# A change to a kernel

A Trainium2 kernel in raw Bass. Each change is traced through the code before it is run; then its result is given, and at the end why.

## The inputs

From the reference program:

~~~python
kernel_name = 'mk_vit_tower_cls_d2_tok_img1024_r4_d69e80'
~~~

The reference program's inputs, by name, type and shape:

~~~text
x: float32 [8, 512, 256, 4]
cls_tok: float32 [1, 1, 256]
L0_tok_weight: float32 [256, 4]
L0_tok_weighted_sum: float32 [256, 256]
L0_attn_sf_w: float32 [256, 256]
L0_attn_sf_b: float32 [256]
L0_attn_mask: float32 [256, 256]
L0_attn_wq: float32 [256, 256]
L0_attn_bq: float32 [256]
L0_attn_wk: float32 [256, 256]
L0_attn_bk: float32 [256]
L0_attn_wv: float32 [256, 256]
L0_attn_bv: float32 [256]
L0_attn_wo: float32 [256, 256]
L0_attn_bo: float32 [256]
L0_attn_ff1_w: float32 [1024, 256]
L0_attn_ff1_b: float32 [1024]
L0_attn_ff2_w: float32 [256, 1024]
L0_attn_ff2_b: float32 [256]
L0_attn_g1: float32 [256]
L0_attn_b1: float32 [256]
L0_attn_g2: float32 [256]
L0_attn_b2: float32 [256]
L0_attn_g3: float32 [256]
L0_attn_b3: float32 [256]
L0_ffn_w_gate: float32 [704, 256]
L0_ffn_w_up: float32 [704, 256]
L0_ffn_w_down: float32 [256, 704]
L1_attn_w_in: float32 [1024, 256]
L1_attn_b_in: float32 [1024]
L1_attn_w_conv: float32 [512, 1, 4]
L1_attn_b_conv: float32 [512]
L1_attn_w_xproj: float32 [32, 512]
L1_attn_w_dt: float32 [16, 512]
L1_attn_b_dt: float32 [16]
L1_attn_w_out: float32 [256, 512]
L1_ffn_W_qkv: float32 [256, 768]
L1_ffn_b_qkv: float32 [768]
L1_ffn_W_gate: float32 [256, 8]
L1_ffn_b_gate: float32 [8]
L1_ffn_W_experts: float32 [8, 256, 256]
L1_ffn_b_experts: float32 [8, 256]
~~~

## The kernel

This version passes the check below. Parts that the changes do not touch are left out, as marked.

~~~python
import concourse.bass as bass
from concourse import mybir
from contextlib import ExitStack
import numpy as np
FP32 = mybir.dt.float32
BF16 = mybir.dt.bfloat16
U32 = mybir.dt.uint32
ALU = mybir.AluOpType
ACT = mybir.ActivationFunctionType
AX = mybir.AxisListType.X
P = 128
B, S, D, DP1 = 8, 512, 256, 4
KD = D // P
NH, HD = 16, 16
# ... lines 15 to 19 left out
TB = S // P
# ... lines 21 to 47 left out
    def __init__(self, eng, sem, base=0):
        self.eng, self.sem, self.base, self.n = eng, sem, base, 0
# ... lines 50 to 63 left out
    def sem(self, name):
        self.used.append(self.nc.alloc_semaphore(f"{self.name}_{name}"))
        return self.used[-1]
# ... lines 67 to 74 left out
def col(env, name, k=0):
    a, n = COLS[name]
    return env.cols[:, a + k:a + k + 1]
class Ahead:
    def __init__(self, region, sem):
        self.region, self.sem, self.at, self.loads = region, sem, 0, []
# ... lines 81 to 94 left out
    def row(self, src):
# ... lines 96 to 110 left out
def pass_constants(nc, env, io):
    a = Area(nc, "const")
    with a.ctx:
# ... lines 114 to 117 left out
        def _(sp):
# ... lines 119 to 123 left out
            blank = env.o[:, 0:2, :].rearrange("p a d -> p (a d)")
            flat = io["diag_parts"].rearrange("c b a x -> (c b a x)").rearrange("(p x) -> p x", p=P)
            sp.dma_start(flat, blank.bitcast(BF16)[:, 0:flat.shape[1]]).then_inc(env.s_blank, 16)
            flat = io["diag"].rearrange("b a x -> (b a x)").rearrange("(p x) -> p x", p=P)
            sp.dma_start(flat, blank[:, 0:flat.shape[1]]).then_inc(env.s_blank, 16)
# ... lines 129 to 292 left out
        self.nc, self.env = nc, env
# ... lines 294 to 301 left out
        nc, env = self.nc, self.env
# ... lines 303 to 309 left out
        nc, env = self.nc, self.env
# ... lines 311 to 325 left out
HALF = NH // 2
# ... lines 327 to 330 left out
def load_stacks(sp, io, m, b, qs, ks, sem, runs=RUNS):
    for at, n in runs:
        rows = slice(0, 2 * HD * n, 2) if at == 0 else slice(2 * HD * (at - 3) + 1, 2 * HD * (at - 3 + n), 2)
        for dst, slot in ((qs, 0), (ks, SLOTS - n)):
            src = io["qk_parts"][m, slot:slot + n, :, bass.ds(1 + TB * b, TB), :].rearrange("c (d h) n t -> (c d) h (n t)", d=HD)
            sp.dma_start(dst[rows, :, :], src).then_inc(sem, 16)
STACKS = 16 * 2 * len(RUNS)
def pass_qkv(nc, env, io):
    a = Area(nc, "qkv")
    ps = env.ps
    with a.ctx:
# ... lines 342 to 365 left out
        def _(sp):
# ... lines 367 to 388 left out
            def class_value_rows():
                sp.wait_ge(env.s_blank, 32)
# ... lines 391 to 513 left out
        def _(pool):
# ... lines 515 to 518 left out
            def class_value():
                ch = Chain(pool, c_v0)
                row = v[0:1, 0, :, :].rearrange("p h d -> p (h d)")
                pool.wait_ge(s_va, 1)
                pool.sem_inc(s_took, 1)
                ch.link(nc.gpsimd.tensor_copy(v0p[:, 0, :], row))
                pool.sem_inc(s_took, 1)
                ch.link(nc.gpsimd.tensor_tensor(v0r[:, :], row, v0p[:, 0, :], ALU.subtract))
# ... lines 527 to 611 left out
class Half:
# ... lines 613 to 616 left out
    def load_stacks(self, sp, io, b, runs=RUNS):
        load_stacks(sp, io, self.n, b, self.qs, self.ks, self.s_stacks, runs)
    def load_values(self, sp, io, b):
        at, f = self.n * HALF * (HD + 1), HALF * (HD + 1)
        sp.dma_start(self.v[:, :, :], io["v_all"][bass.ds(1 + TB * b, TB), :, at:at + f].rearrange("n p f -> p n f"))\
            .then_inc(self.s_values, 16)
class Causal:
# ... lines 624 to 634 left out
    def load_class_values(self, sp, io, runs):
        for at, n in runs:
            for c in range(n):
                for half in range(2):
                    row = NH * (at + c) + HALF * half
                    sp.dma_start(self.vb[row:row + HALF, half, :],
# ... lines 641 to 648 left out
def pass_causal(nc, env, io):
# ... lines 650 to 652 left out
    with a.ctx:
# ... lines 654 to 671 left out
        def weighed(j, kt):
            at = kt * S - kt * (kt - 1) // 2 * P
            return w[:, j, at:at + S - kt * P]
# ... lines 675 to 690 left out
        def _(pe):
# ... lines 692 to 697 left out
            def scores(b, g, kt):
                q = STEPS * b + TB * g + kt
                half, hh = g // 2, HG * (g % 2)
                if kt == 0 and g % 2 == 0:
                    pe.wait_ge(s_stacks[half], STACKS * (b + 1))
                for j in range(HG):
                    last_q, last_j = divmod(HG * q + j - len(BANKS), HG)
                    past(pe, s_p[last_j] if last_j % 2 else s_relu[last_j], last_q + 1)
                    nc.tensor.matmul(ps[:, bank_of(q, j), kt * P:S], halves[half].ks[:, hh + j, kt * P:(kt + 1) * P],
                                     halves[half].qs[:, hh + j, kt * P:S], start=True, stop=True).then_inc(s_sc[j], 1)
# ... lines 708 to 716 left out
            def values(b, g, kt):
                q = STEPS * b + TB * g + kt
                half, hh = g // 2, HG * (g % 2)
                bank = 4 + g % 2
                for j in range(HG):
                    pe.wait_ge(s_p[j], q + 1)
                    last = nc.tensor.matmul(ps[2 * HD * j:2 * HD * j + HD + 1, bank, kt * P:S],
                                            halves[half].v[:, kt, (hh + j) * (HD + 1):(hh + j + 1) * (HD + 1)],
                                            weighed(j, kt), start=False, stop=(kt == TB - 1),
# ... lines 726 to 753 left out
        def _(act):
            def weigh(b, g, kt):
                q = STEPS * b + TB * g + kt
                for j in (0, 2):
                    act.wait_ge(s_sc[j], q + 1)
                    past(act, s_pv, q - TB + 1)
                    nc.scalar.activation(weighed(j, kt), ps[:, bank_of(q, j), kt * P:S], ACT.Relu).then_inc(s_relu[j], 1)
# ... lines 761 to 774 left out
        def _(pool):
            pool.wait_ge(s_const, CONSTS)
            for b in range(0, B):
                for g in range(NG):
                    for kt in range(TB):
                        for j in (0, 2):
                            pool.wait_ge(s_relu[j], STEPS * b + TB * g + kt + 1)
                            nc.gpsimd.tensor_tensor(weighed(j, kt)[:, 0:P], weighed(j, kt)[:, 0:P], causal[:, 0:P],
                                                    ALU.mult).then_inc(s_p[j], 1)
        @block.vector
        def _(dve):
# ... lines 786 to 795 left out
            def weigh(b, g, kt):
                q = STEPS * b + TB * g + kt
                for j in (1, 3):
                    dve.wait_ge(s_sc[j], q + 1)
                    past(dve, s_pv, q - TB + 1)
                    nc.vector.scalar_tensor_tensor(weighed(j, kt), ps[:, bank_of(q, j), kt * P:S], 0.0,
                                                   causal[:, 0:S - kt * P], ALU.max, ALU.mult).then_inc(s_p[j], 1)
# ... lines 803 to 863 left out
    for q, sem in zip(rows, done):
# ... lines 865 to 889 left out
    for q, sem in zip(rows, masked):
# ... lines 891 to 893 left out
    for q, (sem, value) in zip(rows, gaps):
        dve.wait_ge(sem, value)
        q.ch.did(nc.vector.scalar_tensor_tensor(q.val, q.gap, MAGIC, q.val, ALU.add, ALU.add))
    for q, sem in zip(rows, done):
# ... lines 898 to 900 left out
def pass_mlp(nc, env, io):
# ... lines 902 to 905 left out
    with a.ctx:
# ... lines 907 to 1020 left out
        def _(dve):
# ... lines 1022 to 1039 left out
            def round_weights(n):
                if isinstance(n, int) and n == 0:
                    fp4.wait(dve)
                piece = fp4.region[:, bass.ds(PIECE * n, PIECE)]
# ... lines 1044 to 1063 left out
def pass_fp4(nc, env, io):
# ... lines 1065 to 1068 left out
    with a.ctx:
# ... lines 1070 to 1090 left out
        s_wT, s_wc, s_blank = (a.sem(n) for n in ("wT", "wc", "blank"))
# ... lines 1092 to 1098 left out
        def _(sp):
            env.ahead["ssm"].start(sp)
            env.ahead["scan"].start(sp)
            sp.wait_ge(s_blank, 1)
            runs = io["sorted"].rearrange("(p n c) d -> p n (c d)", p=P, c=BLANK)
            n = runs.shape[1] // 3
            zero = env.x[:, 0:BLANK, :].rearrange("p (a c) d -> p a (c d)", a=1)
            for i in range(3):
                sp.dma_start(runs[:, i * n:(i + 1) * n, :], zero.to_broadcast([P, n, BLANK * D])).then_inc(env.s_blank_z, 16)
# ... lines 1108 to 1246 left out
        def _(dve):
            nc.vector.memset(env.x[:, 0:BLANK, :], 0.0).then_inc(s_blank, 1)
# ... lines 1249 to 1284 left out
            for s in range(NT - 3, NT):
                row = (row_h(s, s % 2),)
                normalize_blocks(nc, row, (s_hm,))
                if s < NT - 1:
                    product(s + 1, (s + 1) % 2)
                snap_blocks(dve, nc, row, ((s_hg, s + 1),), (s_hr,))
# ... lines 1291 to 1293 left out
SEQ = 1 + S
# ... lines 1295 to 1474 left out
            def convolve(b):
                n = b + 1
                w = width(b)
                for m in range(MI):
                    ch = Chain(dve, c_dve, 4 + (DC - 1) * (MI * (n - 1) + m)) if w == S else None
                    dve.wait_ge(s_xb, MI * n + m + 1)
                    past(dve, s_xs, MI * (n - 1) + m + 1)
                    wc = [col(env, "w_conv", DC * m + j) for j in range(DC)]
                    if w == B:
                        nc.vector.tensor_scalar(cv[:, m, 0:w], xb[:, m, H:H + w], wc[DC - 1], None, ALU.mult).then_inc(s_cv, 1)
                        continue
                    ch.link(nc.vector.tensor_scalar(cv[:, m, :], xb[:, m, 0:S], wc[0], None, ALU.mult))
                    for j in range(1, DC):
                        ins = nc.vector.scalar_tensor_tensor(cv[:, m, :], xb[:, m, j:j + S], wc[j], cv[:, m, :],
                                                             ALU.mult, ALU.add)
                        if j < DC - 1:
                            ch.link(ins)
                        else:
                            ins.then_inc(s_cv, 1)
            nc.vector.memset(xb[:, :, 0:H - 1], 0.0)
            norm(-1)
            convolve(-1)
            ch = Chain(dve, c_dve)
            for m in range(MI):
                ch.did(nc.vector.tensor_copy(xb[:, m, H - 1:H], xb[:, m, H:H + 1]))
            ch.wait()
            dve.sem_inc(s_xb0, 1)
            norm(0)
            with dve.Fori(1, B) as b:
                norm(b)
                convolve(b - 1)
            convolve(B - 1)
CAP = (NT + 1) * P
NSLOT = 2 * NT + E - 1
ROWS = E * CAP + NSLOT * P
ROUTE = E + E + NT + E * E + NSLOT
GC = E + 2 * NH
BLANK = 5
# ... lines 1513 to 1518 stand in the diff
    T_Z, V, CN, GT = 0, 2, 3, 5
# ... lines 1520 to 1526 stand in the diff
        scan = env.ahead["scan"]
        b_dt, w_out, group = scan.b_dt, scan.w_out, scan.group
        pre = env.ahead["moe"]
        wqk, wv, wg, we, b_g, b_v, route = pre.wqk, pre.wv, pre.wg, pre.we, pre.b_g, pre.b_v, pre.route
        pos, gates = env.pos, env.gates
        base, iota, steps, upto, number = (route[:, i:i + n] for i, n in
                                           ((0, E), (E, E), (2 * E, NT), (2 * E + NT, E * E), (2 * E + NT + E * E, NSLOT)))
        flat_o, flat_x = (x.rearrange("p n d -> p (n d)") for x in (env.o[:, :, :], env.x[:, :, :]))
        t = flat_o[:, 0:8 * SEQ].rearrange("p (n t) -> p n t", n=8)
        ys = flat_o[:, 6 * S * 2:6 * S * 2 + SEQ]
        x = env.planes
        w_b = flat_x[:, 6 * S * 2:6 * S * 2 + B * D].rearrange("p (b d) -> p b d", b=B)
        y0 = a.sb("y0", [P, P])
        bias_q = a.sb("bias_q", [P, KD])
        kq = a.sb("kq", [P, KD, 2, B, NH])
        wgc = a.sb("wgc", [P, KD, B, GC])
        bias_c = a.sb("bias_c", [P, B, GC])
        z = a.sb("zn", [P, NZ, D])
        zT = a.sb("zT", [P, 4, D])
        rest = a.sb("rest", [P, 2, QK_W])
        parts = a.sb("parts", [P, NQ, 2, SLOTS, P], BF16)
        v = a.sb("v", [P, NV, NH, HD + 1])
        lg0 = a.sb("lg0", [P, E])
        top = a.sb("top", [P, NT, E])
        ex = a.sb("ex", [P, NT, E])
        total = a.sb("total", [P, NT])
        share = a.sb("share", [P, NT])
        which = a.sb("which", [P, E], U32)
        chosen = a.sb("chosen", [P, 3, 2, E], BF16)
        place = a.sb("place", [P, 2, E])
        place_f = a.sb("place_f", [P, 2])
        tri = a.sb("tri", [P, 2, P], BF16)
        start = a.sb("start", [1, 3, E], BF16)
        one = a.sb("one", [1, P], BF16)
        full = a.sb("full", [1, E, NT])
        blocks = a.sb("blocks", [1, 3, E])
        order = a.sb("order", [1, E, E])
        room = env.heads.room
        after = room.rearrange("p a t -> p (a t)")[0:1, 0:2 * NSLOT * E].rearrange("p (n j e) -> p n j e", n=2, e=E)
        slot_f = a.sb("slot_f", [1, 3, NSLOT])
        slot_row = a.sb("slot_row", [1, NSLOT], U32)
        slot_e = a.sb("slot_e", [1, NSLOT], U32)
        b_rep = a.sb("b_rep", [P, E, D])
        zs_6 = a.sb("zs", [P, NS, D])
        zs = [zs_6[:, i, :] for i in range(NS)] + [zT[:, i, :] for i in range(NY - NS)]
        y = [z[:, i, :] for i in range(NY)]
        staged = zs_6.rearrange("p n d -> p (n d)")
        wT = staged[:, 0:8 * P].rearrange("p (w k i) -> p w k i", w=2, k=KD)
        b_qk = staged[:, 8 * P:12 * P].rearrange("p (n q) -> p n q", n=4)
        zsT = room[:, 2, :].rearrange("p (n d) -> p n d", n=2)
        w_now = room[:, 0:2, :].rearrange("p n (k d) -> p n k d", k=KD)
        st = a.sb("st", [P, 2, 2, 6])
        mv = a.sb("mv", [P, 2, 2, 2])
        rs = a.sb("rs", [P, 2, 2])
        ve = a.sb("ve", [P, 2, 2])
        nm = a.sb("nm", [P, 2, 2])
        no = a.sb("no", [P, 1])
        warm = a.sb("warm", [P, 1])
        bias_4 = a.sb("bias_4", [P, 4])
        s_u, s_e, s_l, s_m, s_a, s_ys, s_y0, s_h0, s_mm, s_h, c_dve = (
            a.sem(n) for n in ("u", "e", "l", "m", "a", "ysc", "y0s", "h0", "mm", "h", "c_dve"))
        s_fold, s_kq, s_kq0, s_in, s_wT, s_wTs, s_M, s_wg, s_bc, s_q0 = (
            a.sem(n) for n in ("fold", "kqs", "kq0", "in", "wTp", "wTs", "M", "wgs", "bcs", "q0"))
        s_stat, s_rs, s_z, c_ln, c_rs = (a.sem(n) for n in ("stat", "rss", "zs_", "c_ln", "c_rs"))
        s_T, s_zT, s_g, s_mx, s_ex, s_qk, s_v, s_p0, s_rest, s_p1, s_p2, s_va = (
# ... lines 1592 to 1598 stand in the diff
        U, ABS, EX, LN1, DEL, M, AA, AABS = range(8)
        BX, HS = U, ABS
        def live(s):
            return 0 <= s < NT
        def members(p):
            return (0,) if p < 0 else (2 * p + 1, 2 * p + 2)
        def pair_of(s):
            return (s - 1) // 2
        def part_at(u, c, n):
            return parts[:, u, n % 2, c if n < 2 else SLOTS - 1 - c, :]
        def bias_of(n):
            return bias_q[:, n:n + 1] if n < 2 else col(env, "bk1", n - 2)
        @block.sync
        def _(sp):
            sp.dma_start(b_rep[:, :, :].rearrange("p e d -> p (e d)"),
                         io["b_experts"].rearrange("e d -> (e d)").rearrange("(a n) -> a n", a=1).to_broadcast([P, E * D]))\
                .then_inc(s_in, 16)
            def values_out(s):
                sp.wait_ge(s_va, s + 1)
                sp.dma_start(io["v_all"][s], v[:, s % NV, :, :].rearrange("p h d -> p (h d)")).then_inc(s_vout[s % NV], 16)
            def parts_out(s):
                u = (s - 1) % NQ
                sp.wait_ge(s_p2, s)
                sp.dma_start(io["qk_parts"][:, :, :, s, :].rearrange("m j p t -> p (m j) t"),
                             parts[:, u, :, :, :].rearrange("p m j t -> p (m j) t")).then_inc(s_out[u], 16)
            values_out(0)
            for s in range(1, NT - 2):
                values_out(s)
                parts_out(s)
                if s == 12:
                    sp.wait_ge(s_ys, 2)
                    for w in range(NQ):
                        sp.wait_ge(s_out[w], 16 * 2)
                    for w in range(NV):
                        sp.wait_ge(s_vout[w], 16 * 2)
                    env.heads.load_class(sp, io)
                if s >= 12 and s % 4 == 0 and s < 28:
                    env.heads.load_piece(sp, io, 0, 0, 0, (s - 12) // 4)
            sp.wait_ge(s_slots, 1)
            for i in range(NZ):
                sp.wait_ge(s_scat[i], 32 * ((NT - i + NZ - 1) // NZ))
            sp.wait_ge(s_wTs, 2)
            for j in range(NSLOT):
                if j == NS:
                    for s in (NT - 2, NT - 1):
                        values_out(s)
                        parts_out(s)
                    sp.wait_ge(s_qk, NT - 1)
                    sp.wait_ge(s_v, NT)
                row = sp.value_load(slot_row[0:1, j:j + 1], min_val=0, max_val=ROWS - P)
                past(sp, s_dT, j - NY + 1)
                sp.dma_start(zs[j % NY], io["sorted"][bass.ds(row, P), :]).then_inc(s_zs[j % NY], 16)
# ... lines 1651 to 1658 stand in the diff
                sp.wait_ge(s_vout[w], 16 * ((NT + NV - 1 - w) // NV))
        @block.tensor
        def _(pe):
            pe.wait_ge(s_fold, 1)
            nc.tensor.matmul(ps[:, CN, 0:E], one[:, :], start[:, 0, :], start=True, stop=False, skip_group_check=True)
            nc.tensor.matmul(ps[:, GT, 64:64 + 2 * E], one[:, :], start[:, 1:3, :].rearrange("p n e -> p (n e)"),
                             start=True, stop=True, skip_group_check=True)
            for w in range(2):
                for k in range(KD):
                    for i in range(KD):
                        last = nc.tensor.transpose(ps[:, (6, 7)[w], (KD * k + i) * P:(KD * k + i + 1) * P],
                                                   wqk[:, i, (2 * w + k) * P:(2 * w + k + 1) * P], env.ident[:, :])
                last.then_inc(s_wT, 1)
            def carry(p):
                if p == 1:
                    pe.wait_ge(s_wTs, 2)
                past(pe, s_h, p - 1)
                for i in range(2):
                    at = 1 + ((2 * p + i) % TB) * P
                    last = nc.tensor.matmul(ps[:, Y[p % 2], i * D:(i + 1) * D], ys[:, at:at + P], w_b[:, 2 * p // TB, :],
                                            start=True, stop=True)
                last.then_inc(s_mm, 1)
            def transposes(s):
                pe.wait_ge(s_z, s + 1)
                past(pe, s_zT, s)
                for k in range(KD):
                    last = nc.tensor.transpose(ps[:, T_Z, k * P:(k + 1) * P], z[:, s % NZ, k * P:(k + 1) * P], env.ident[:, :])
                last.then_inc(s_T, 1)
            def gate(s):
                pe.wait_ge(s_zT, s + 1)
                past(pe, s_chosen, s)
                past(pe, s_place, s - 1)
                if s == 1:
                    pe.wait_ge(s_wg, KD)
                    pe.wait_ge(s_bc, 1)
                b, width = (0, E) if s == 0 else ((s - 1) // TB, GC)
                for k in range(KD):
                    last = nc.tensor.matmul(ps[:, GT, 0:width], zT[:, s % 4, k * P:(k + 1) * P], wgc[:, k, b, 0:width],
# ... lines 1697 to 1785 left out
            def turn(j):
                pe.wait_ge(s_zs[j % NY], 16 * (j // NY + 1))
                past(pe, s_dz, j - 1)
                for k in range(KD):
                    last = nc.tensor.transpose(ps[:, D_T[j % 2], k * P:(k + 1) * P], zs[j % NY][:, k * P:(k + 1) * P],
                                               env.ident[:, :])
                last.then_inc(s_dT, 1)
            def expert(j):
                pe.wait_ge(s_dz, j + 1)
                pe.wait_ge(s_dW, j + 1)
                past(pe, s_y, j - 1)
# ... lines 1797 to 1799 left out
                last.then_inc(s_dM, 1)
# ... lines 1801 to 1806 left out
        def _(act):
# ... lines 1808 to 1863 left out
            act.wait_ge(s_slots, 1)
            for j in range(NSLOT):
                e = act.value_load(slot_e[0:1, j:j + 1], min_val=0, max_val=E - 1)
                past(act, s_dM, j - NW + 1)
                nc.scalar.copy(w_now[:, j % NW, :, :].rearrange("p k d -> p (k d)"),
                               we[:, bass.ds(e, 1), :].rearrange("p a f -> p (a f)")).then_inc(s_dW, 1)
        @block.gpsimd
        def _(pool):
# ... lines 1872 to 1886 left out
            def scatter(s):
                pool.wait_ge(s_place, s + 1)
                for j in range(2):
                    nc.gpsimd.indirect_dma_start(io["sorted"], bass.IndirectOffsetOnAxis(ap=pos[:, s, j:j + 1], axis=0),
# ... lines 1891 to 1893 left out
            pool.wait_ge(env.s_blank_z, 48)
# ... lines 1895 to 1903 left out
            pool.wait_ge(s_slots, 1)
            for j in range(NSLOT - LAST):
                row = pool.value_load(slot_row[0:1, j:j + 1], min_val=0, max_val=ROWS - P)
                pool.wait_ge(s_y, j + 1)
                nc.gpsimd.dma_start(io["sorted"][bass.ds(row, P), :], y[j % NY]).then_inc(s_yout[j % NY], 16)
            for i in range(NY):
                pool.wait_ge(s_yout[i], 16 * ((NSLOT - LAST - i + NY - 1) // NY))
        @block.vector
        def _(dve):
# ... lines 1913 to 1944 left out
            nc.vector.tensor_tensor(ys, t[:, HS, :], x[:, Z_IN, :], ALU.mult).then_inc(s_ys, 1)
            dve.wait_ge(s_ys, 1)
            nc.vector.tensor_scalar(y0[:, 0:B], group, ys[:, 0:1], None, ALU.mult).then_inc(s_ys, 1)
# ... lines 1948 to 2015 left out
            def slots():
# ... lines 2017 to 2038 left out
                nc.vector.tensor_scalar(slot_row[:, :], slot_f[:, 1, :], float(P), None, ALU.mult).then_inc(s_slots, 1)
                dve.wait_ge(s_slots, 1)
# ... lines 2041 to 2048 left out
            def turned(j):
                dve.wait_ge(s_dT, j + 1)
                past(dve, s_dM, j - 1)
                nc.vector.tensor_copy(zsT[:, j % 2, :], ps[:, D_T[j % 2], 0:D]).then_inc(s_dz, 1)
            def result(j):
# ... lines 2054 to 2056 left out
                dve.wait_ge(s_dM, j + 1)
                past(dve, s_yout[j % NY], 16 * (j // NY))
                nc.vector.tensor_tensor(y[j % NY], ps[:, D_Y[j % 2], 0:D],
                                        b_rep[:, bass.ds(e, 1), :].rearrange("p a d -> p (a d)"), ALU.add).then_inc(s_y, 1)
# ... lines 2061 to 2063 left out
            for i in range(NT + 4):
# ... lines 2065 to 2081 left out
                if i - 2 == NT - 1:
                    slots()
# ... lines 2084 to 2091 left out
VW = HALF * (HD + 1)
LOADED = STACKS + 16
class Heads:
    def __init__(self, env, keep):
# ... lines 2096 to 2107 left out
        self.s_load, self.s_w = keep.sems("load", 4), keep.sem("heads_w")
    def load(self, sp, io, b, half, buf):
        load_stacks(sp, io, half, b, self.qs[:, buf, :, :], self.ks[:, buf, :, :], self.s_load[buf])
        sp.dma_start(self.v[:, buf, :, :], io["v_all"][bass.ds(1 + TB * b, TB), :, half * VW:(half + 1) * VW]
# ... lines 2112 to 2138 left out
def slots():
    for s in range(UNITS + 2):
        yield Slot(s)
def pass_attend(nc, env, io):
# ... lines 2143 to 2149 left out
    SC, MX, CTX, MISC = 0, RING, 2 * RING, 2 * RING + 1
    with a.ctx:
# ... lines 2152 to 2185 left out
            a.sem(n) for n in ("msc", "mxs", "nm", "A", "AT", "np", "D1", "P", "pss", "B", "PT", "C", "t2", "D",
                               "ocs", "oo"))
        s_sc, s_p = (a.sems(n, HG) for n in ("sc", "p"))
        land = env.early[0][:, 0:8 * D].rearrange("p (n d) -> p n d", n=8)
        s_land, s_e, s_e1 = a.sems("land", 8), a.sem("e"), a.sem("e1")
        s_pv, s_ctxs, s_t, s_n, s_o, c_max, c_cls, c_div, s_cw, s_took, s_zero, s_cls, s_out, c_parts = (
            a.sem(n) for n in ("pv", "ctxs", "t", "n", "os", "c_max", "c_cls", "c_div", "cws", "took", "zero",
                               "cls", "out", "c_parts"))
        block = a.block()
        STEPS = 2 * TB
        def weighed(j, k):
            return (w_a, w_b)[k // 2 % 2][:, j, k % 2, :]
        @block.sync
        def _(sp):
            def store(b):
                sp.wait_ge(s_o, NG * b + NG)
                sp.sem_inc(s_took, 1)
                sp.dma_start(io["out"][bass.ds(b, 1), 1:S + 1, :].rearrange("a (t p) d -> p (a t) d", p=P),
                             env.h[:, bass.ds(1 + TB * b, TB), :]).then_inc(s_out, 16)
            def class_rows():
                sp.wait_ge(env.s_blank, 32)
                for half in range(2):
                    sp.dma_start(io["diag"][:, half, :].rearrange("b (h x) -> b h x", h=HALF)[:, :, 0:HD + 1],
                                 v0[:, half * VW:(half + 1) * VW].rearrange("b (h d) -> b h d", d=HD + 1)).then_inc(s_diag, 16)
                sp.wait_ge(s_v0p, 1)
                for c in range(3):
                    for half in range(2):
                        sp.dma_start(io["diag_parts"][c, :, half, :].rearrange("b (h x) -> b h x", h=HALF)[:, :, 0:HD + 1],
                                     v0p[:, c, half * VW:(half + 1) * VW].rearrange("b (h d) -> b h d", d=HD + 1))\
                            .then_inc(s_diag, 16)
                sp.wait_ge(s_diag, 128)
                sp.wait_ge(s_zero, 1)
                for at, n in GROUPS:
                    for c in range(n):
                        sp.dma_start(vb[at + HALF * c:at + HALF * (c + 1), :, :, :].rearrange("h b a x -> h (b a) x"),
                                     io["diag_parts"][c, :, :, 0:HALF * HALF * 2 * HD]
                                     .rearrange("b a (h x) -> h (b a) x", h=HALF)).then_inc(s_vb, 16)
                sp.dma_start(vbd[:, :, :, :, :].rearrange("h b a g d -> h (b a) (g d)"),
# ... lines 2224 to 2229 stand in the diff
            for x in slots():
                if x.has(1):
                    u = x.half(1)
                    sp.wait_ge(s_np, x.n(1) + 1)
                    past(sp, s_pv, STEPS * (x.n(1) - 1))
                    sp.sem_inc(s_took, 1)
                    for c in range(3):
                        sp.dma_start(qs[R + c:R + c + 1, x.buf(1), :, :], nparts[NR:NR + HALF, c, :]).then_inc(s_nmd[u], 16)
                if x.has(2) and (x.i is not None or x.s + 2 < UNITS):
                    sp.wait_ge(s_pv, STEPS * (x.n(2) + 1))
                    sp.sem_inc(s_took, 1)
                    heads.load(sp, io, x.b(-2), x.half(2), x.buf(2))
                if x.has(1):
                    sp.wait_ge(s_oc, x.n(1) + 1)
                    sp.sem_inc(s_took, 1)
                    sp.dma_start(io["o_cls"][bass.ds(x.b(1), 1), u * HALF * HD:(u + 1) * HALF * HD],
                                 oc[:, :, :].rearrange("p h d -> p (h d)")).then_inc(s_oo, 16)
                if x.follows() and x.half(3) == 1:
                    store(x.b(3))
            sp.wait_ge(s_oo, 16 * UNITS)
            sp.dma_start(cls[:, :], io["o_cls"]).then_inc(s_clsin, 16)
            store(B - 1)
            sp.wait_ge(s_cls, 1)
            sp.dma_start(io["out"][:, 0, :], env.h[0:B, 0, :]).then_inc(s_out, 16)
            sp.wait_ge(s_out, 16 * (B + 1))
        @block.tensor
        def _(pe):
            pe.wait_ge(s_prod, 1)
            for half in range(2):
                for m in range(KD):
                    last = nc.tensor.matmul(ps[0:HALF, MISC, half * B:(half + 1) * B],
                                            env.head_mask[:, m, half * HALF:(half + 1) * HALF], prod[:, m, :],
                                            start=(m == 0), stop=(m == KD - 1))
            last.then_inc(s_self, 1)
            def max_scores(x, h, t):
                i = TB * h + t
                if i == 0:
                    pe.wait_ge(s_load[x.buf(0)], LOADED * (x.turn(0) + 1))
# ... lines 2268 to 2277 left out
            def scores(x, k, j):
# ... lines 2279 to 2282 left out
                g, kt = k // TB, k % TB
# ... lines 2284 to 2290 left out
                nc.tensor.matmul(ps[:, SC + i % RING, :], ks[:, x.buf(2), HG * g + j, kt * P:(kt + 1) * P],
                                 qs[:, x.buf(2), HG * g + j, :], start=True, stop=True).then_inc(s_sc[j], 1)
            def class_values(n, b, half, k):
                g, kt = k // TB, k % TB
                if kt == 0:
# ... lines 2296 to 2302 left out
            def values(n, half, buf, k):
                g, kt = k // TB, k % TB
                for j in range(HG):
                    pe.wait_ge(s_p[j], STEPS * n + k + 1)
                    last = nc.tensor.matmul(ps[2 * HD * j:2 * HD * j + HD + 1, CTX, :],
                                            v[:, buf, kt, (HG * g + j) * (HD + 1):(HG * g + j + 1) * (HD + 1)],
                                            weighed(j, k), start=False, stop=(kt == TB - 1),
# ... lines 2310 to 2352 left out
            for x in slots():
# ... lines 2354 to 2357 left out
                        if j == 1 and k % TB == 2 and x.has(2):
                            class_values(x.n(2), x.b(2), x.half(2), k - 2)
                        if j == 3 and k % 2 == 0:
                            if k and x.has(2):
                                values(x.n(2), x.half(2), x.buf(2), k - 2)
                                values(x.n(2), x.half(2), x.buf(2), k - 1)
                            if k == 0 and x.follows():
                                values(x.n(3), x.half(3), x.buf(3), STEPS - 2)
                                values(x.n(3), x.half(3), x.buf(3), STEPS - 1)
                        if x.has(0):
                            max_scores(x, k, j)
                        if x.has(2):
                            scores(x, k, j)
            end = Slot(UNITS - 1)
            values(end.n(0), end.half(0), end.buf(0), STEPS - 2)
            values(end.n(0), end.half(0), end.buf(0), STEPS - 1)
            turn(2 * UNITS - 1, 1, s_n, 2 * UNITS - 1)
        @block.scalar
        def _(act):
            def take(group, parity):
                act.wait_ge(s_pv, TB * (group + 1))
                past(act, s_t, group - 1)
                nc.scalar.copy(ctx[:, parity, :], ps[:, CTX, :]).then_inc(s_ctxs, 1)
            def class_work(x, k):
                c, u = x.n(1), x.half(1)
                if k == 1 and x.has(1):
                    act.wait_ge(s_A, c + 1)
                    past(act, s_D1, c)
                    nc.scalar.copy(turned, ps[:, MISC, :]).then_inc(s_AT, 1)
                if k == 2 and x.has(1):
                    act.wait_ge(s_AT, c + 1)
                    past(act, s_cwp, c)
                    nc.scalar.activation(cw[:, :], turned[0:CR, :], ACT.Exp)
                    nc.scalar.activation(cwp[:, u, :], turned[0:CR, :], ACT.Exp).then_inc(s_cw, 1)
                if k == 3 and x.has(1):
                    act.wait_ge(s_D1, c + 1)
                    past(act, s_B, c)
                    past(act, s_t2, c)
# ... lines 2396 to 2405 stand in the diff
                        for j in range(HG):
                            if j == 3 and k == 0 and x.follows():
                                take(2 * x.n(2) - 1, 1)
                            if j == 3 and k == 4:
                                take(2 * x.n(2), 0)
                            if j == 3:
                                class_work(x, k)
                            act.wait_ge(s_sc[j], q + 1)
                            nc.scalar.activation(weighed(j, k), ps[:, SC + (HG * k + j) % RING, :], ACT.Exp)\
                                .then_inc(s_p[j], 1)
                    if not x.has(2):
                        class_work(x, k)
                    if k == 4 and x.has(1):
                        act.wait_ge(s_B, c + 1)
                        past(act, s_C, c)
                        nc.scalar.copy(pT[:, :, :], ps[:, MISC, 0:TB * HALF].rearrange("p (t h) -> p t h", h=HALF))\
                            .then_inc(s_PT, 1)
            take(2 * UNITS - 1, 1)
        @block.gpsimd
        def _(pool):
            def add(group, parity, b, g):
                pool.wait_ge(s_n, group + 1)
                pool.wait_ge(s_e, TB * (b + 1))
                pool.sem_inc(s_took, 1)
                rows = bass.ds(1 + TB * b, TB)
                hs = env.h[:, rows, HG * HD * g:HG * HD * (g + 1)]
                nc.gpsimd.tensor_tensor(hs, hs, o[:, parity, :, :], ALU.add).then_inc(s_o, 1)
            def parts(x):
                c = x.n(1)
                ch = Chain(pool, c_parts, 3 * c)
                pool.wait_ge(s_AT, c + 1)
                if x.i is not None or c >= 1:
                    pool.wait_ge(s_nmd[1 - x.half(1)], 48 * (x.b(2) + 1))
                past(pool, s_o, 2 * x.n(2) - 1)
                pool.sem_inc(s_took, 1)
                minus = turned[SPLIT, :]
                rest, p = nrest[SPLIT, :], [nparts[SPLIT, i, :] for i in range(3)]
                ch.link(nc.gpsimd.tensor_copy(p[0], minus))
# ... lines 2444 to 2463 left out
            def class_sides(x):
                pool.wait_ge(s_mm, x.n(1) + 1)
                pool.sem_inc(s_took, 1)
                rows = bass.ds(TB * x.b(1), TB)
                at = E + x.half(1) * HALF
                for r, n in GROUPS:
                    last = nc.gpsimd.tensor_tensor(
                        side[:, :, r:r + HALF * n].rearrange("p t (a h) -> p t a h", a=n),
                        env.cs[:, rows, at:at + HALF].rearrange("p t (a h) -> p t a h", a=1).to_broadcast([P, TB, n, HALF]),
                        mm[:, :, :].rearrange("p t (a h) -> p t a h", a=1).to_broadcast([P, TB, n, HALF]), ALU.subtract)
                last.then_inc(s_nm, 1)
            ORDER = list(range(1, NT)) + [0]
            def fetch(i):
                s = ORDER[i]
                past(pool, s_e, i - 3)
                for j in range(2):
                    at = 2 * (i % 4) + j
                    nc.gpsimd.indirect_dma_start(land[:, at, :], None, io["sorted"],
                                                 bass.IndirectOffsetOnAxis(ap=env.pos[:, s, j:j + 1], axis=0))\
                        .then_inc(s_land[at], 16)
            def combine(i):
                s, at = ORDER[i], 2 * (i % 4)
                ch = Chain(pool, s_e1, 2 * i)
                for j in range(2):
                    pool.wait_ge(s_land[at + j], 16 * (i // 4 + 1))
                pool.sem_inc(s_took, 1)
                ch.link(nc.gpsimd.tensor_tensor(land[:, at:at + 2, :], land[:, at:at + 2, :],
                                                env.gates[:, s, :].rearrange("p (j a) -> p j a", a=1).to_broadcast([P, 2, D]),
                                                ALU.mult))
                pool.sem_inc(s_took, 1)
                ch.link(nc.gpsimd.tensor_tensor(env.h[:, s, :], env.h[:, s, :], land[:, at, :], ALU.add))
                pool.sem_inc(s_took, 1)
                nc.gpsimd.tensor_tensor(env.h[:, s, :], env.h[:, s, :], land[:, at + 1, :], ALU.add).then_inc(s_e, 1)
            ch = Chain(pool, c_v0)
            pool.wait_ge(s_w, 32)
            pool.sem_inc(s_took, 1)
            ch.link(nc.gpsimd.tensor_copy(v0p[:, 0, :], v0))
            pool.sem_inc(s_took, 1)
            ch.link(nc.gpsimd.tensor_tensor(v0r[:, :], v0, v0p[:, 0, :], ALU.subtract))
            pool.sem_inc(s_took, 1)
            ch.link(nc.gpsimd.tensor_copy(v0p[:, 1, :], v0r[:, :]))
            pool.sem_inc(s_took, 1)
            nc.gpsimd.tensor_tensor(v0p[:, 2, :], v0r[:, :], v0p[:, 1, :], ALU.subtract).then_inc(s_v0p, 1)
            pool.wait_ge(s_v0p, 1)
# ... lines 2508 to 2513 stand in the diff
                    parts(x)
                    class_weights(x)
                owed = [i for i in (2 * x.s, 2 * x.s + 1) if i < NT]
                for i in owed:
                    fetch(i)
                if x.follows():
                    add(2 * x.n(2) - 1, 1, x.b(3), 2 * x.half(3) + 1)
                for i in owed:
                    if x.follows():
                        pool.wait_ge(s_o, 2 * x.n(2))
                    elif x.s == 0:
                        pool.wait_ge(s_one, 1)
                    past(pool, s_e, i)
                    pool.sem_inc(s_took, 1)
                    combine(i)
                pool.wait_ge(s_e, min(2 * x.s + 2, NT))
                pool.sem_inc(s_took, 1)
                if x.has(2):
                    add(2 * x.n(2), 0, x.b(2), 2 * x.half(2))
            end = Slot(UNITS - 1)
            add(2 * UNITS - 1, 1, end.b(0), 2 * end.half(0) + 1)
        @block.vector
        def _(dve):
            nc.vector.memset(side[:, :, :], 0.0)
            nc.vector.tensor_tensor(prod[:, :, :], env.qk0[:, 0:2, :], env.qk0[:, 2:4, :], ALU.mult).then_inc(s_prod, 1)
            dve.wait_ge(s_self, 1)
            nc.vector.tensor_copy(own_s[:, :, :].rearrange("h a b -> h (a b)"), ps[0:HALF, MISC, 0:2 * B])
            def largest(x):
                unit = x.n(0)
                dve.wait_ge(s_mx, MAXIMA * (unit + 1))
                past(dve, s_A, unit)
                rows = bass.ds(TB * x.b(0), TB)
                at = E + x.half(0) * HALF
                env.take_wait_dve()
                nc.vector.tensor_tensor(mm[:, :, :], mx[:, :, :], env.cs[:, rows, at:at + HALF], ALU.max).then_inc(c_max, 1)
                dve.wait_ge(c_max, unit + 1)
                env.take_wait_dve()
                nc.vector.tensor_scalar(side[:, :, NR:NR + HALF], mm[:, :, :], -1.0, None, ALU.mult)
                nc.vector.tensor_copy(side[:, :, KR:KR + HALF], env.cs[:, rows, NH + at:NH + at + HALF]).then_inc(s_mm, 1)
            CL = 2 + 1 + 1
            def class_max(x):
# ... lines 2555 to 2559 left out
                ch.link(nc.vector.tensor_tensor(m1[:, 1:2], m1[:, 0:1], own_s[:, x.half(1), bass.ds(x.b(1), 1)], ALU.max))
# ... lines 2561 to 2573 left out
            def class_divide(x):
# ... lines 2575 to 2578 left out
                row = ps[0:1, MISC, 0:VW].rearrange("p (h d) -> p h d", d=HD + 1)
                ch.link(nc.vector.reciprocal(rc[:, :], row[:, :, HD:HD + 1].rearrange("p h a -> p (h a)")))
                nc.vector.tensor_tensor(oc[:, :, :], row[:, :, 0:HD],
# ... lines 2582 to 2592 left out
            for x in slots():
# ... lines 2594 to 2624 left out
def build(nc, io):
    keep = Area(nc, "keep")
    with keep.ctx:
        env = Lasting()
        env.h = keep.sb("h", [P, NT, D])
        env.x = keep.sb("x", [P, NT, D])
        env.o = keep.sb("o", [P, NT, D])
        env.ident = keep.sb("ident", [P, P])
        env.cols = keep.sb("cols", [P, NCOLS])
        env.ones = keep.sb("ones", [P, P])
        env.mhalf = keep.sb("mhalf", [P, 1])
        env.eps = keep.sb("eps", [P, 1])
        env.qk0 = keep.sb("qk0", [P, 4, B])
        env.kbd = keep.sb("kbd", [P, KD, NH])
        env.head_mask = keep.sb("head_mask", [P, KD, NH])
        env.gap = keep.sb("gap", [P, 1])
        env.ps = keep.ctx.enter_context(nc.psum_tensor("ps", [P, 8, 512], FP32))
        env.gap_pool = keep.sb("gap_pool", [P, 1])
        def take_wait_dve():
            nc.vector.memset(env.gap[0:1, :], 0.0)
        def take_wait_pool():
            nc.gpsimd.tensor_tensor(env.gap_pool[:, :], env.eps[:, :], env.eps[:, :], ALU.add)
        env.take_wait_dve, env.take_wait_pool = take_wait_dve, take_wait_pool
        env.early = [keep.sb("early0", [P, 6400]), keep.sb("early1", [P, 5400])]
        env.ahead = {}
        for name, region in (("qkv", 0), ("mlp", 1), ("fp4", 0), ("ssm", 1), ("scan", 1), ("moe", 0)):
            env.ahead[name] = Ahead(env.early[region], keep.sem(f"w_{name}"))
        w = env.ahead["qkv"]
        w.wqk, w.wv = [w.matrix(io["wqT"]), w.matrix(io["wkT"])], w.matrix(io["wvT"])
        w.bv = w.rows(io["bv"])
        w = env.ahead["mlp"]
        w.wo, w.f1, w.f2 = w.matrix(io["woT"]), w.matrix(io["ff1T"]), w.matrix(io["ff2T"])
        w.bo, w.b2 = w.row(io["bo"]), w.row(io["ff2_b"])
        w = env.ahead["fp4"]
        w.wn = [w.matrix(io["w_gate"]), w.matrix(io["w_up"]), w.matrix(io["w_down"])]
        w = env.ahead["ssm"]
        w.w_in, w.w_pr, w.b_z = w.matrix(io["w_inT"]), w.matrix(io["w_prT"]), w.rows(io["b_z"])
        env.ahead["scan"].at = w.at
        w = env.ahead["scan"]
        w.b_dt, w.w_out, w.group = w.rows(io["b_dt"]), w.rows(io["w_outT"]), w.rows(io["group"])
        w = env.ahead["moe"]
        w.wqk, w.wv = w.matrix(io["W_qkv"][:, 0:2 * D]), w.matrix(io["W_qkv"][:, 2 * D:3 * D])
        w.wg = w.matrix(io["W_gate"])
        at = w.at
        for e in range(E):
            w.matrix(io["W_experts"][e])
        w.we = env.early[0][:, at:w.at].rearrange("p (e f) -> p e f", e=E)
        w.b_g, w.b_v, w.route = w.row(io["b_gate"]), w.row(io["b_v1"]), w.row(io["route"])
        w.tri = w.rows(io["tri"])
        at = w.at
        env.pos = env.early[0][:, at:at + 2 * NT].bitcast(U32).rearrange("p (s j) -> p s j", j=2)
# ... lines 2676 to 2682 stand in the diff
                env.causal = Causal(nc)
                with env.causal.area.ctx:
                    env.causal.reserve()
                    pass_qkv(nc, env, io)
                    pass_causal(nc, env, io)
            elif step is not pass_causal:
                step(nc, env, io)
PASSES = [pass_constants, pass_tokens, pass_qkv, pass_causal, pass_mlp, pass_fp4, pass_ssm_in, pass_experts, pass_attend]
def kernel(**inputs):
    import numpy as _np
    import concourse.bacc as _bacc
    from concourse import mybir as _mybir
    from concourse.bass_utils import run_bass_kernel_spmd as _run
    nc = _bacc.Bacc("TRN2", target_bir_lowering=False, num_devices=1)
    i = {k: _np.asarray(v) for k, v in inputs.items()}
    def cols(v):
        return v.reshape(-1, P).T
    def row(name):
        return i[name].reshape(1, -1)
    def by_element(v):
        return v.reshape(v.shape[:-1] + (2, HALF, HD)).swapaxes(-1, -2).reshape(v.shape)
    sent = {
        "xk": i["x"].reshape(B * TB, P, KD, P, DP1).transpose(0, 3, 4, 2, 1).reshape(B * TB, P, DP1 * KD, P),
        "cls_tok": i["cls_tok"],
        "ident": _np.eye(P, dtype=_np.float32),
        "wsT": i["L0_tok_weighted_sum"].T,
        "head_mask": by_element(_np.kron(_np.eye(NH, dtype=_np.float32), _np.ones((1, HD), _np.float32))).T,
        "row_pick": _np.kron(_np.eye(P, B, dtype=_np.float32), _np.ones((1, NH), _np.float32)),
        "own": _np.kron(_np.eye(NH, dtype=_np.float32), _np.ones((1, HD + 1), _np.float32)),
        "causal": _np.concatenate([_np.triu(_np.ones((P, P), _np.float32)), _np.ones((P, S - P), _np.float32)], axis=1),
        "wqT": by_element(i["L0_attn_wq"].T),
        "wkT": by_element(i["L0_attn_wk"].T),
        "wvT": i["L0_attn_wv"].T,
        "bv": row("L0_attn_bv"),
        "woT": i["L0_attn_wo"].T,
        "bo": row("L0_attn_bo"),
        "ff1T": i["L0_attn_ff1_w"].T,
        "ff2T": i["L0_attn_ff2_w"].T,
        "ff2_b": row("L0_attn_ff2_b"),
# ... lines 2722 to 2735 left out
        "b_gate": row("L1_ffn_b_gate"),
# ... lines 2737 to 2743 left out
        "sf_b": row("L0_attn_sf_b"),
# ... lines 2745 to 2751 left out
    arrays, io = {}, {}
# ... lines 2753 to 2755 left out
        io[name] = nc.dram_tensor(f"in_{name}", a.shape, _mybir.dt.from_np(a.dtype), kind="ExternalInput").ap()
# ... lines 2757 to 2761 left out
def scratch(nc, io):
# ... lines 2763 to 2768 left out
    io["sorted"] = nc.dram_tensor("sorted", (ROWS, D), FP32, kind="Internal").ap()
    io["cls_parts"] = nc.dram_tensor("cls_parts", (3, NH, NT - 1, P), BF16, kind="Internal").ap()
~~~

## The check

Each version is built for the chip and then run in the instruction-level simulator with its race detector on. The run must end, and the outputs must be finite and agree with the reference within bounds. A version can fail by a data race, a semaphore race, a deadlock, NaN or inf, wrong values, a read of memory that it has not written, or a refusal by the build. The simulator fills memory that was never written with NaN and refuses most reads of bytes that still belong to an earlier tile.

## Change 1, to the kernel above

~~~diff
--- before.py
+++ after.py
@@ -1513,6 +1513,7 @@
 def projected(i):
     lag = 1 if i < 8 else 2 if i < 16 else 3
     return None if i in (8, 16) or not 0 <= i - lag < NT else i - lag
+LAST_BLOCKS = 14
 def pass_experts(nc, env, io):
     a = Area(nc, "moe")
     ps = env.ps
@@ -1520,7 +1521,7 @@
     QK, Y = (1, 6), (4, 7)
     D_T, D_Y = (T_Z, GT), (7, CN)
     NZ, NW, NY, NV, NQ, NS = 10, 2, 10, 4, 3, 6
-    LAST = 4
+    LAST = LAST_BLOCKS
     IOTA, ZERO = slice(64, 64 + E), slice(64 + E, 64 + E + 2)
     NP = B * TB // 2
     with a.ctx:
@@ -1592,7 +1593,7 @@
             a.sem(n) for n in ("T", "zTs", "gs", "mx", "exs", "qk", "vs", "p0", "rests", "p1", "p2", "va"))
         s_lg, s_chosen, s_count, s_place, s_all, s_n, c_g, c_p, c_n = (
             a.sem(n) for n in ("lgs", "chosens", "count", "places", "all", "n", "c_g", "c_p", "c_n"))
-        s_slots, s_dT, s_dz, s_dW, s_dM, s_y, s_last = (a.sem(n) for n in ("slots", "dT", "dz", "dW", "dM", "ys", "last"))
+        s_slots, s_dT, s_dz, s_dW, s_dM, s_y = (a.sem(n) for n in ("slots", "dT", "dz", "dW", "dM", "ys"))
         s_out, s_vout, s_scat, s_zs, s_yout = (a.sems("out", NQ), a.sems("vout", NV), a.sems("scat", NZ), a.sems("zin", NY),
                                                a.sems("yout", NY))
         block = a.block()
@@ -1651,8 +1652,7 @@
             for j in range(NSLOT - LAST, NSLOT):
                 row = sp.value_load(slot_row[0:1, j:j + 1], min_val=0, max_val=ROWS - P)
                 sp.wait_ge(s_y, j + 1)
-                sp.dma_start(io["sorted"][bass.ds(row, P), :], y[j % NY]).then_inc(s_last, 16)
-            sp.wait_ge(s_last, 16 * LAST)
+                sp.dma_start(io["sorted"][bass.ds(row, P), :], y[j % NY]).then_inc(env.s_last, 16)
             for w in range(NQ):
                 sp.wait_ge(s_out[w], 16 * ((NT - 1 - w + NQ - 1) // NQ))
             for w in range(NV):
@@ -2224,6 +2224,7 @@
                              io["diag"][:, :, 0:HALF * VW].rearrange("b a (h x) -> h (b a) x", h=HALF)).then_inc(s_vb, 16)
             heads.load(sp, io, 0, 1, 1)
             sp.wait_ge(s_w, 32)
+            sp.wait_ge(env.s_last, 16 * LAST_BLOCKS)
             class_rows()
             heads.load(sp, io, 1, 0, 2)
             heads.load(sp, io, 1, 1, 3)
@@ -2396,10 +2397,10 @@
                     nc.scalar.activation(m1[:, 3:4], own_s[:, u, bass.ds(x.b(1), 1)], ACT.Exp, bias=m1[:, 2:3])\
                         .then_inc(s_ps, 1)
                     nc.scalar.activation(pc[:, :], turned[KR:KR + HALF, :], ACT.Exp, bias=m1[:, 2:3]).then_inc(s_P, 1)
+            act.wait_ge(env.s_last, 16 * LAST_BLOCKS)
             for x in slots():
                 c, u = x.n(1), x.half(1)
                 for k in range(STEPS):
-                    kt = k % TB
                     if x.has(2):
                         q = STEPS * x.n(2) + k
                         past(act, s_pv, q - 3)
@@ -2508,6 +2509,7 @@
             pool.sem_inc(s_took, 1)
             nc.gpsimd.memset(vb[:, :, :, :], 0.0).then_inc(s_zero, 1)
             nc.gpsimd.memset(ks[R:R + 3, :, :, :], 1.0).then_inc(s_one, 1)
+            pool.wait_ge(env.s_last, 16 * LAST_BLOCKS)
             for x in slots():
                 if x.has(1):
                     class_sides(x)
@@ -2676,7 +2678,7 @@
         env.gates = env.early[0][:, at + 2 * NT:at + 4 * NT].rearrange("p (s j) -> p s j", j=2)
         env.heads = Heads(env, keep)
         env.cs = env.early[1][:, env.heads.end:env.heads.end + (NT - 1) * GC].rearrange("p (n c) -> p n c", c=GC)
-        env.s_blank, env.s_blank_z = keep.sem("blank"), keep.sem("blank_z")
+        env.s_blank, env.s_blank_z, env.s_last = keep.sem("blank"), keep.sem("blank_z"), keep.sem("last")
         env.planes = env.x.rearrange("p n d -> p (n d)")[:, BLANK * D:BLANK * D + 5 * SEQ].rearrange("p (n t) -> p n t", n=5)
         for step in PASSES:
             if step is pass_qkv:
~~~

### Trace

1. The diff in order.
 - Hunk 1 adds the module constant `LAST_BLOCKS = 14`.
 - Hunk 2 sets `LAST = LAST_BLOCKS`, so 4 becomes 14. `LAST` bounds gpsimd's store loop, sync's store loop and gpsimd's final `s_yout` waits.
 - Hunk 3 drops `s_last` from the area semaphores of `pass_experts`.
 - Hunk 4 makes sync's stores of `y[j % NY]` increment `env.s_last`, and removes `sp.wait_ge(s_last, 16 * LAST)`.
 - Hunk 5 adds a sync wait for `env.s_last` at 16*14 = 224 in `pass_attend`, before `class_rows()`.
 - Hunk 6 adds the same wait on scalar before its slot loop and removes the local `kt`.
 - Hunk 7 adds the same wait on gpsimd after the memsets of `vb` and `ks`.
 - Hunk 8 allocates `env.s_last` in `keep`.

2. Sizes. `TB` = 512/128 = 4 and B*TB = 32. `env.h` is indexed with `bass.ds(1 + TB * b, TB)`, whose last row for b=7 is 32, and `ORDER` covers 0..NT-1. So NT = 33. `NSLOT = 2 * NT + E - 1` = 65 + E. The definition of E is left out; E = 8 serves as an example and gives NSLOT = 73. The argument is repeated below without E.

3. Split of the stores. gpsimd runs `for j in range(NSLOT - LAST)`, which was j = 0..68 and is now j = 0..58. Each trip increments `s_yout[j % NY]` by 16. sync runs `for j in range(NSLOT - LAST, NSLOT)`, which was 69..72 and is now 59..72, 14 stores. Together they cover each block once, so no output block is missed or stored twice.

4. gpsimd's tail waits. `16 * ((NSLOT - LAST - i + NY - 1) // NY)` with 59 blocks: i=0 gives (59+9)//10 = 6, for blocks 0,10,..,50. i=8 gives 60//10 = 6, for 8,..,58. i=9 gives 59//10 = 5, for 9,..,49. The counts match what gpsimd itself issues, so this tail closes.

5. Who guards the reuse of a `y` slot? There are NY = 10 slots, `y[i] = z[:, i, :]`. `result(j)` on vector writes `y[j % NY]` after `past(dve, s_yout[j % NY], 16 * (j // NY))`. The definition of `past` is left out. Its uses, such as `past(sp, s_dT, j - NY + 1)` and `past(pe, s_zT, s)`, have the form of a wait for at least the value that is skipped at or below zero. For positive values it is a wait.
 - First trips: j=0..9 ask for 0, so nothing is waited for.
 - Middle: j=35 asks `s_yout[5]` >= 48. Blocks 5, 15 and 25 are all below 59 and stored by gpsimd, giving 48. It closes.
 - j=59 asks `s_yout[9]` >= 80; blocks 9,19,29,39,49 give 80. It closes.
 - j=68 asks `s_yout[8]` >= 96; blocks 8,..,58 give 96. It closes.

6. Last trips. j=69 asks `s_yout[9]` >= 16*6 = 96. The earlier blocks in slot 9 are 9,19,29,39,49 and 59. Block 59 is now stored by sync with `.then_inc(env.s_last, 16)`, so `s_yout[9]` stops at 80. Can another increment make up the 16? Among the printed lines, `s_yout` is increased only by the `then_inc` in gpsimd's loop, bounded by NSLOT - 14. The wait for 96 is never met.

7. Does this depend on E? For any j >= NSLOT - 4, j - 10 >= NSLOT - 14, so the previous user of the slot belongs to sync's range. The increments reaching `s_yout[j % NY]` are then j//10 - 1, while j//10 are asked for. All of the last four blocks have this defect; the first met is j = NSLOT - 4. The general bound is LAST <= NY.

8. Was the old count consistent, as a check of the reading? With LAST = 4, gpsimd stored 0..68. j=69 asked for 96 and had 9,..,59, six stores. j=72 asked `s_yout[2]` >= 112 and had 2,12,..,62, seven stores. Both closed exactly. Since 4 is less than 10, no block of sync's range ever had a successor in its slot.

9. Who is held by the stall? Vector is a queue that stops at the wait, so `s_y` stays at 69, having been raised for blocks 0..68. sync proceeds through `sp.wait_ge(s_y, j + 1)` for j=59..68, storing ten blocks, and stops at j=69 on `s_y` >= 70. `env.s_last` can reach 160 at most, never 224. gpsimd completes its 59 stores and its tail. Tensor can run a little further: `expert` has `past(pe, s_y, j - 1)`, so j=70 needs 69 and may pass, and j=71 needs 70 and stops. Vector cannot finish `pass_experts`, and no engine can release it.

10. Could sync's loads stall earlier? The load loop waits `past(sp, s_dT, j - NY + 1)`; the last, j=72, asks for 63. `turn` needs `s_zs` and `s_dz`, neither tied to stores by sync. Vector's `result` for the early blocks depends on gpsimd, whose loop does not wait for sync's store loop. Sync leaves its load loop and only then stores 59 onward. No result up to j=68 needs a sync store, so the stall stays at j=69.

11. The shared semaphore. Fourteen DMAs increment `env.s_last`, and the only waits are for the full 224. The Trainium skill's DMA page warns that partial counts of a shared semaphore do not identify a DMA. A wait for the total of all increments is sound in itself, and `keep.sem` outlives the experts' area. No semaphore race arises from these lines.

12. The waits in `pass_attend`. gpsimd's wait stands before the first `fetch`, which reads `io["sorted"]`, so that read would be ordered after the stores. Vector's `memset(side[:, :, :], 0.0)` has no printed wait on `env.s_last`. Could `side` lie on the old `z` while a store still reads it? Addresses and the end-of-block behaviour are not printed, so this stays open. It would matter only after `pass_experts` completes, which step 9 rules out for vector.

13. Removal of `kt` in scalar. The printed body uses `k`, `q`, `j` and `weighed(j, k)`; none of its lines names `kt`. Nothing is undefined there.

14. Ranking. The missing `s_yout` increments are certain on every schedule and stop vector at block NSLOT - 4 inside `pass_experts`. The possible overlap of attend buffers with in-flight stores is conditional and comes later. The forecast is a deadlock: vector waits for 96 on a semaphore that ends at 80 in the example, with sync and tensor waiting on vector.

Verdict before the run: it deadlocks (chance of passing: 3 in 100).

### Result

The version deadlocked.

~~~text
DeadlockException: Deadlock detected!
simulate(): machine quiescent with 5 timeline(s) still parked — deadlock:
  The program has branches, so an instruction said to be still to come may never run.
  Core 0: DVE is stuck at I-33888 (FusedRegOps, just before kernel.py:2059): moe_yout9 (Sem203) is 80 and must be >= 96. Everything found on this core that adds to it has run; PL I-22041 (DMACopy, kernel.py:1908) is the last in program order.
  Core 0: PL is stuck at I-24759 (EventSemaphore, just before kernel.py:71): barrier_Pool_Activation_PE_DVE_SP_gather (Sem96) is 1 and must be >= 4. SP I-24756 (Drain) would add 1, but comes 21 instructions after I-33478, where SP is stuck; 18 more instructions would add to it.
  Core 0: PE is stuck at I-18938 (EventSemaphore, just before kernel.py:1798): moe_dz (Sem163) is 71 and must be >= 72. DVE I-24687 (TensorCopy, kernel.py:2052) would add 1, but comes 3 instructions after I-33888, where DVE is stuck; 1 more instruction would add to it.
  Core 0: SP is stuck at I-33478 (FusedRegOps, just before kernel.py:1655): moe_ys (Sem166) is 69 and must be >= 70. DVE I-24678 (TensorTensor, kernel.py:2059) would add 1, but comes 1 instruction after I-33888, where DVE is stuck; 3 more instructions would add to it.
  Core 0: ACT is stuck at I-24751 (EventSemaphore, just after kernel.py:1868): barrier_Pool_Activation_PE_DVE_SP_release (Sem97) is 0 and must be >= 1. PL I-24760 (EventSemaphore, just before kernel.py:71) would add 4, but comes 1 instruction after I-24759, where PL is stuck; 4 more instructions would add to it.
~~~

## Trying a fix

Steps 6 and 7 found this: moe_yout9 is 80 and must be >= 96 because block 59 signals `env.s_last`. Their bound LAST <= NY supplies the repair: 10 blocks stay with sync, no slot among them has a successor, and the deferred wait stays.

~~~diff
--- before.py
+++ after.py
@@ -1514,5 +1514,5 @@
     lag = 1 if i < 8 else 2 if i < 16 else 3
     return None if i in (8, 16) or not 0 <= i - lag < NT else i - lag
-LAST_BLOCKS = 14
+LAST_BLOCKS = 10
 def pass_experts(nc, env, io):
     a = Area(nc, "moe")
~~~

With the example of 73 blocks, gpsimd stores 0..62, so block 72 finds 112 on `s_yout[2]` and block 69 finds 96 on `s_yout[9]`. The three waits on `env.s_last` follow the constant to 160. The risk left is the one of step 12: vector or gpsimd may write an attend buffer over `z` while sync's stores still read it. Addresses are not printed, so that weighs clearly against certainty. Chance of passing: 69 in 100.

The patched version passed the check.

The pass confirms that ten blocks on sync leave the reuse waits satisfiable, and no race was reported against the deferred stores; the patched version was not run on a chip. The patch cures the fault and gives up four of the fourteen blocks. Whether the overlap that the forecast feared can occur rests on left-out addresses. The deferred waits passed only together, so no hunk is proven alone.

## Why change 1 failed

The deciding rule comes from the code: as long as `result` waits on `s_yout` alone and counts every earlier block of the slot, every block whose slot of `y` is used again must be stored by gpsimd, since only gpsimd's stores raise `s_yout`. `LAST` may therefore be at most `NY`. Before the change `LAST` = 4 kept to that bound. With `LAST` = 14 the reuse wait of block NSLOT - 4 cannot be met on any schedule, so a chip would hang too; the Trainium skill's page on debugging hangs names an unsatisfiable semaphore wait as a usual cause.

The trace in hindsight. The trace's forecast of a deadlock was right. Step 6 decided it, naming the semaphore, the value 80 and the target 96 exactly; step 7 made it independent of E and gave the bound that the patched version uses.

Step 9 is false in one detail: "j=71 needs 70 and stops" names the wrong wait. `expert(71)` first executes `pe.wait_ge(s_dz, j + 1)`, and the message has tensor there with 71 against 72. The stop at block 71 itself is right.

Step 2's E = 8 was an example; the message's values fit it. Step 5 read `past` from its uses, since its definition is left out, and the message bears the reading out. Step 12's doubt also applies to the patched version, which keeps the deferred stores; its pass shows no race found by the simulator and settles nothing about the chip.

To carry over. When stores of a rotating buffer are moved to another queue with another semaphore, check that no later reuse wait on the old semaphore still counts a moved store. For a range at the end of the loop this means that it is no longer than the number of slots; a longer range, or one from the middle, needs reuse waits that follow both semaphores.
